# A change to a kernel

A Trainium2 kernel in raw Bass. Each change is traced through the code before it is run; then its result is given, and at the end why.

## The inputs

From the reference program:

~~~python
kernel_name = 'mk_vit_tower_cls_d2_tok_img2048_r4_7a0588'
~~~

The reference program's inputs, by name, type and shape:

~~~text
x: float32 [16, 128, 64, 2]
cls_tok: float32 [1, 1, 512]
L0_tok_log_dt: float32 [128, 2]
L0_tok_Lambda: float32 [64, 2]
L0_attn_W_in: float32 [512, 64]
L0_attn_W_fwd: float32 [64, 128]
L0_attn_W_bwd: float32 [64, 128]
L0_attn_W_out: float32 [128, 512]
L0_attn_gamma: float32 [512]
L0_attn_beta: float32 [512]
L0_ffn_gate_w: float32 [8, 512]
L0_ffn_w_gate: float32 [8, 256, 512]
L0_ffn_w_up: float32 [8, 256, 512]
L0_ffn_w_down: float32 [8, 512, 256]
L0_ffn_sh_gate: float32 [512, 512]
L0_ffn_sh_up: float32 [512, 512]
L0_ffn_sh_down: float32 [512, 512]
L0_ffn_se_gate_w: float32 [1, 512]
L1_attn_Wq: float32 [32, 512]
L1_attn_Wk: float32 [32, 512]
L1_attn_Wog: float32 [512, 512]
L1_attn_Wig: float32 [512, 512]
L1_attn_g_weight: float32 [512]
L1_ffn_gate_w: float32 [8, 512]
L1_ffn_w_gate: float32 [8, 512, 352]
L1_ffn_w_up: float32 [8, 512, 352]
L1_ffn_w_down: float32 [8, 352, 512]
L1_ffn_sw_gate: float32 [512, 1408]
L1_ffn_sw_up: float32 [512, 1408]
L1_ffn_sw_down: float32 [1408, 512]
L1_ffn_shared_gate_w: float32 [512, 1]
~~~

## The kernel

This version passes the check below. Parts that the changes do not touch are left out, as marked.

~~~python
from contextlib import ExitStack
import concourse.bass as bass
import numpy as np
from concourse import mybir
F32 = mybir.dt.float32
F32R = mybir.dt.float32r
I32 = mybir.dt.int32
U32 = mybir.dt.uint32
ALU = mybir.AluOpType
ACT = mybir.ActivationFunctionType
AX = mybir.AxisListType
P = 128
NB = 16
NH = 128
NS = 64
L = 512
D = 512
KD = D // P
T = NB + 1
NCOL = NB * NH
NTOK = NB * (NH + 1)
SEQ = NH + 1
NQ = 4
QC = 512
LN_EPS = 1e-5
SILU_SCALE = 32 ** -0.5
TB = 8
TI, TJ = 8, 64
# ... lines 29 to 33 left out
class Chain:
    def __init__(self, eng, sem, base=0):
        self.eng, self.sem, self.base, self.n = eng, sem, base, 0
    def put(self, ins):
        self.n += 1
        ins.then_inc(self.sem, 1)
    def wait(self):
        self.eng.wait_ge(self.sem, self.base + self.n)
    def link(self, ins):
        self.put(ins)
        self.wait()
# ... lines 45 to 49 left out
def is_first(i):
    return isinstance(i, int) and i == 0
def bc(ap, dim, n):
    shape = list(ap.shape)
    shape[dim] = n
    return ap.to_broadcast(shape)
class Arena:
    def __init__(self, tensor, at=0, origin=0):
        self.tensor, self.at, self.origin = tensor, at, origin
    def take(self, *shape, rows=P, dt=F32):
        size = int(np.prod(shape))
        flat = self.tensor[0:rows, self.at - self.origin:self.at - self.origin + size]
        self.at += size + size % 2
        assert self.at - self.origin <= self.tensor.shape[1], self.at
        if dt != F32:
            flat = flat.bitcast(dt)
        if len(shape) == 1:
            return flat
        names = [f"d{k}" for k in range(len(shape))]
        return flat.rearrange(f"p ({' '.join(names)}) -> p {' '.join(names)}",
                              **{n: s for n, s in zip(names[1:], shape[1:])})
def tokenizer(nc, sem, sb, ps, d, h0, hb, h_in):
    a = Arena(sb)
    HH, NG = NH // 2, 3
# ... lines 74 to 151 left out
    def vector(v):
        c = Chain(v, dch)
        v.wait_ge(par_in, 8 * 16)
        def exp_parts(x):
            X, N, R, PM, S, NI = x, en, er, ep, es, eni
# ... lines 157 to 168 left out
        c.link(v.scalar_tensor_tensor(out=dt, in0=ep, scalar=1.0, in1=es, op0=ALU.add, op1=ALU.mult))
# ... lines 170 to 175 left out
        c.link(v.scalar_tensor_tensor(out=ktf, in0=kc[:, 1, 0:NK], scalar=pos[:, 0:1], in1=kc[:, 0, 0:NK], op0=ALU.mult, op1=ALU.add))
# ... lines 177 to 184 left out
        c.link(v.scalar_tensor_tensor(out=t0, in0=t0, scalar=-MAGIC, in1=p1, op0=ALU.add, op1=ALU.subtract))
        c.put(v.tensor_scalar(p1, t0, -1.0, None, ALU.mult))
        c.link(v.tensor_scalar(q, fb, V2, None, ALU.mult))
        c.put(v.scalar_tensor_tensor(out=q, in0=fa, scalar=V3, in1=q, op0=ALU.mult, op1=ALU.add))
        c.link(v.tensor_scalar(t0, fb, V1, None, ALU.mult))
        c.link(v.scalar_tensor_tensor(out=t0, in0=fa, scalar=V2, in1=t0, op0=ALU.mult, op1=ALU.add))
# ... lines 191 to 227 left out
        c.link(v.scalar_tensor_tensor(out=em, in0=es, scalar=-1.0, in1=em, op0=ALU.add, op1=ALU.add))
# ... lines 229 to 237 left out
        c.put(v.scalar_tensor_tensor(out=xr, in0=dr, scalar=lam[:, 0:1], in1=s0, op0=ALU.mult, op1=ALU.subtract))
        c.link(v.scalar_tensor_tensor(out=xi, in0=dr, scalar=lam[:, 1:2], in1=s1, op0=ALU.mult, op1=ALU.add))
        c.put(v.tensor_tensor(s0, xr, xr, ALU.mult))
        c.link(v.tensor_tensor(s1, xi, xi, ALU.mult))
        c.link(v.scalar_tensor_tensor(out=s0, in0=s0, scalar=1e-7, in1=s1, op0=ALU.add, op1=ALU.add))
# ... lines 243 to 254 left out
        c.link(v.scalar_tensor_tensor(out=ncai, in0=ncai, scalar=-1.0, in1=ncar, op0=ALU.mult, op1=ALU.subtract))
        v.tensor_tensor(ncar, tb, ta, ALU.subtract).then_inc(tabr, 1)
        v.wait_ge(w_in, 64)
        for k in range(NHC):
# ... lines 259 to 266 left out
            for b in range(2):
                h8 = slice(k * HC + b * H8, k * HC + (b + 1) * H8)
                o8 = slice(b * H8, (b + 1) * H8)
                part = ps[:, 4:6, :].rearrange("p b (h i c) -> p (b h) i c", i=TI, c=NB)
# ... lines 271 to 273 left out
                v.tensor_tensor(U4[:, o8], U4[:, o8], part, ALU.add).then_inc(ur, 1)
# ... lines 275 to 294 left out
    def scalar(s):
# ... lines 296 to 311 left out
        for k in range(NHC):
# ... lines 313 to 317 left out
            for b in range(2):
                s.wait_ge(prod, 2 * k + b + 1)
                s.activation(ob[:, u, b * QC:(b + 1) * QC], ps[:, 2 * u + b, :], ACT.Copy).then_inc(evac, 1)
    def tensor(t):
        for k in range(NHC):
            u = k % 2
            t.wait_ge(br, 3 * k + 3)
            for b in range(2):
# ... lines 326 to 328 left out
                for h in range(H8):
                    hh = H8 * b + h
                    o = ps[:, 2 * u + b, h * TJ:(h + 1) * TJ]
                    mm = t.matmul(o, ub[:, u, hh, :], bb[:, u, hh, :], start=True, stop=True)
                mm.then_inc(prod, 1)
# ... lines 334 to 345 left out
def early(t):
    return isinstance(t, int) and t < 2
class Norm:
# ... lines 349 to 357 left out
    def closed(self, c):
        self.count += c.n
# ... lines 360 to 376 left out
    def solve_some(self, v, c, tiles, eps=LN_EPS):
# ... lines 378 to 408 left out
def scan_layer(nc, sem, sb, ps, d, h_in, g, at):
    a = Arena(sb, at)
    hb, xn, xnT, yb, ident, norm = g.h, g.xn, g.xnT, g.y, g.ident, g.norm
# ... lines 412 to 415 left out
    F = (lambda x: x.rearrange("p b s -> p (b s)"))
# ... lines 417 to 449 left out
    def vector(v):
        v.wait_ge(h_in[0], 32)
        norm.clear(v)
        c = norm.chain(v)
        for tiles in GROUPS:
            for t in tiles:
                if t % NQ == 0:
                    v.wait_ge(h_in[t // NQ], 16 if t == NB else 32)
                norm.take_stats(v, hb, t)
                c.n += 1
            norm.solve_some(v, c, tiles)
            for t in tiles:
                norm.apply(v, xn, hb, t).then_inc(xr, 1)
# ... lines 463 to 477 left out
        def y_stats(n):
            r = tile_rows(n)
            v.wait_ge(outp, YORDER.index(n) + 1)
            c.put(v.bn_stats(norm.stats[0:r, n, :], ps[0:r, y_bank(n), :]))
            stats_at[n] = c.base + c.n
        def y_mean(n):
            r = tile_rows(n)
            v.wait_ge(norm.sem, stats_at[n])
            c.put(v.bn_aggr(norm.mv[0:r, n, :], norm.stats[0:r, n, :]))
            aggr_at[n] = c.base + c.n
        def y_gamma(n):
            r = tile_rows(n)
            y = ps[0:r, y_bank(n), :]
            v.wait_ge(norm.sem, aggr_at[n])
            v.scalar_tensor_tensor(out=y if n in own else yb[0:r, n, :], in0=y, scalar=norm.mv[0:r, n, 0:1], in1=gam[0:r], op0=ALU.subtract, op1=ALU.mult).then_inc(yr, 1)
# ... lines 493 to 500 left out
        norm.newton(v, c, norm.mv[:, :, 1], 1.0, LN_EPS)
        norm.closed(c)
        y_solved.append(norm.count)
        v.wait_ge(hbr, T)
        v.wait_ge(yr, T)
        def h_own(k):
            n = own[k]
            r = tile_rows(n)
            v.scalar_tensor_tensor(out=hb[0:r, n, :], in0=ps[0:r, y_bank(n), :], scalar=norm.rstd[0:r, n:n + 1], in1=hb[0:r, n, :], op0=ALU.mult, op1=ALU.add).then_inc(hr, 1)
        def own_stats(k):
            v.wait_ge(hr, k + 1)
            norm.take_stats(v, hb, own[k])
        def lent_stats(k):
            v.wait_ge(tch, k + 1)
            norm.take_stats(v, hb, lent[k])
# ... lines 516 to 519 left out
        for k in range(FREED):
            lent_stats(k)
            what, i = todo.pop(0)
            what(i)
        for what, i in todo:
            what(i)
    def gpsimd(p):
# ... lines 527 to 535 left out
        for k, n in enumerate(lent):
# ... lines 537 to 539 left out
    def scalar(s):
# ... lines 541 to 552 left out
        s.wait_ge(norm.sem, y_solved[0])
        for n in lent:
            r = tile_rows(n)
            s.activation(yb[0:r, n, :], yb[0:r, n, :], ACT.Copy, scale=norm.rstd[0:r, n:n + 1]).then_inc(ctr, 1)
    def tensor(t):
        t.wait_ge(w_in, 3 * 16)
        def project(cols, w, bank):
            for k in range(KD):
                mm = t.matmul(ps[:, bank, 0:w], win[:, k, :], xnT[:, k, cols], start=(k == 0), stop=(k == KD - 1))
            mm.then_inc(zp, 1)
        for n in range(T):
# ... lines 564 to 567 left out
            if n == 7:
                project(slice(0, QC), QC, 2)
        t.wait_ge(tev, T)
        for q in range(1, NQ):
            project(slice(q * QC, (q + 1) * QC), QC, 2 + q)
        project(slice(NCOL, NTOK), NB, 6)
        t.wait_ge(zr, NQ + 1)
        t.wait_ge(w_fb, 16 * 7)
        def gates(c, u):
            if not early(c):
# ... lines 578 to 584 left out
        for i, n in enumerate(YORDER):
# ... lines 586 to 591 left out
    def done(sp):
        sp.wait_ge(hr, KEPT)
        sp.wait_ge(tch, FREED)
    return sync, vector, gpsimd, scalar, tensor, done
NE = 8
NTILE = (2 * NTOK + NE * (P - 1)) // P
NSLOT = NTILE * P
# ... lines 599 to 604 stand in the diff
    hb, ident, norm = g.h, g.ident, g.norm
    xn = Arena(g.low).take(T, D)
    NF = -(-F // P)
    FR = [min(P, F - P * f) for f in range(NF)]
    GW, DW = KD * 2 * F, NF * D
    EW = GW + DW
    SGW = KD * 2 * SF
    ex = g.experts[:, 0:NE * EW].rearrange("p (e w) -> p e w", e=NE)
    exg, exd = (lambda e, k, j, w: ex[:, e, k * 2 * F + j:k * 2 * F + j + w]), (lambda e, f, r: ex[0:r, e, GW + f * D:GW + (f + 1) * D])
    r = Arena(g.rounded, g.y_at, g.y_at)
    xnL = r.take(KD, NTOK)
    wrh, wrl = r.take(KD, NE + 1), r.take(KD, NE + 1)
# ... lines 617 to 631 stand in the diff
    lg, oh0, oh1, t8, mm8 = (a.take(T, NE) for _ in range(5))
    sg, m1, m2, wt = a.take(T), a.take(T), a.take(T), a.take(2, T)
    iota, iot, valid = a.take(NE), a.take(NTILE), a.take(T)
    tri, ones = xg[:, 0, 0:P], xg[:, 0, P:2 * P]
    cnt, base, incl, one8 = (a.take(NE) for _ in range(4))
    cni = a.take(NE, dt=I32)
    slot_u, pos_u, tmp_u = a.take(2, T, dt=U32), a.take(2, T, dt=U32), a.take(T, dt=U32)
    tab, idx = a.take(T, 2, 2), a.take(NTILE, 2)
    tab_u, idx_u = tab.bitcast(U32), idx.bitcast(U32)
    cmp = Arena(g.high, w.at, g.high_at).take(NTILE * NE).rearrange("p (t e) -> p t e", e=NE)
    etab = a.take(NTILE)
    eti = a.take(NTILE, dt=I32)
    xd, slots, hd = dram["xn"], dram["slots"], dram["h"]
    xd_rows, hd_rows = by_sequence(xd), by_sequence(hd)
    xr, turned, tev = sem(name + "_xn_ready"), sem(name + "_turned"), sem(name + "_xnT_ready")
    r_in, rp, sgm = sem(name + "_router_loaded"), sem(name + "_scores_and_ranks"), sem(name + "_sigmoids")
    w_in, whr, wlr = sem(name + "_weights_loaded"), sem(name + "_weights_hi"), sem(name + "_weights_lo")
    wrr, xl, scp, scr = sem(name + "_router_split"), sem(name + "_xnT_lo_ready"), sem(name + "_scoresT"), sem(name + "_scoresT_ready")
    gu, silr, mulr = sem(name + "_gate_up"), sem(name + "_silu"), sem(name + "_hidden_raw")
# ... lines 651 to 657 stand in the diff
    tx, txr = sem(name + "_rows_turned"), sem(name + "_rowsT_ready")
    eg, esr, ehr = sem(name + "_e_gate_up"), sem(name + "_e_silu"), sem(name + "_e_hidden")
    th, thr = sem(name + "_e_hidden_turned"), sem(name + "_e_hiddenT_ready")
    ed, eyr = sem(name + "_e_down"), sem(name + "_e_out_ready")
    yst = [sem(f"{name}_e_out_stored{u}") for u in range(2)]
    hst = sem(name + "_h_stored")
    def load_block(sp, name2, dst_g, dst_d, b, s):
        sp.dma_start(dst_g, d[name2 + "_gate_up"][b].rearrange("p k f -> p (k f)")).then_inc(s, 16)
        full = NF if FR[-1] == P else NF - 1
        sp.dma_start(dst_d(slice(0, P), 0, full), d[name2 + "_down"][b, 0:full * P, :].rearrange("(f p) n -> p f n", p=P)).then_inc(s, 16)
        if full < NF:
            sp.dma_start(dst_d(slice(0, FR[-1]), full, NF), d[name2 + "_down"][b, full * P:F, :].unsqueeze(1)).then_inc(s, 16)
    def load_expert(sp, e, s):
        load_block(sp, name, ex[:, e, 0:GW], lambda r, f0, f1: ex[r, e, GW + f0 * D:GW + f1 * D].rearrange("p (f n) -> p f n", n=D), e, s)
    def sync(sp):
        before(sp)
        sp.dma_start(wr, d[name + "_router"]).then_inc(r_in, 16)
        for dst, src in ((iota, d["iota8"]), (iot, d["iota_tiles"])):
# ... lines 676 to 700 left out
        sp.dma_start(idx_u, slots.rearrange("(p t) o -> p t o", t=NTILE)).then_inc(ix, 16)
        def more(b):
            sp.wait_ge(wlr, b)
            sp.wait_ge(whr, b)
            shared(b)
        with sp.Fori(3, NSH) as b:
            more(b)
# ... lines 708 to 714 stand in the diff
        sp.wait_ge(dn, NSH * T)
        for e in range(2, NE):
            load_expert(sp, e, e_in[e // 2])
        for k in range(1, NE // 2):
            sp.wait_ge(e_in[k], 2 * 16 * WD)
            sp.sem_inc(rt, 1)
    def stored(sp):
        for u in range(2):
            sp.wait_ge(yst[u], 16 * (NTILE // 2))
    def blocks(eng, body):
        pairs = (NSH - 2) // 2
# ... lines 726 to 728 left out
            body(2 * i + 2, 0)
        for b in range(2 * pairs + 1, NSH):
            body(b, b % 2)
    ACT_STEPS = [("silu", 0), ("silu", 1), ("hi", 0), ("hi", 1), ("silu", 2), ("hi", 2), ("split", 0),
                 ("silu", 3), ("hi", 3), ("silu", 4), ("hi", 4)]
    DVE_STEPS = [("early", 4), ("mul", 0), ("mul", 1), ("late", 4), ("lo", 0), ("lo", 1), ("early", 1), ("mul", 2), ("late", 1),
                 ("lo", 2), ("early", 2), ("split", 0), ("mul", 3), ("late", 2), ("lo", 3), ("early", 3), ("mul", 4), ("late", 3), ("lo", 4)]
# ... lines 736 to 756 stand in the diff
        return isinstance(b, int) and b == NSH - 1
    def vector(v):
        norm.solve(v)
        def lo(t, u):
            v.wait_ge(tev, t + 1)
            r = tile_rows(t)
            src = ps[:, u, 0:KD * r].rearrange("p (k n) -> p k n", k=KD)
            cols = slice(NCOL, NTOK) if r == NB else bass.ds(t * P, P)
            v.tensor_tensor(xnL[:, :, cols], src, xnT[:, :, cols], ALU.subtract).then_inc(xl, 1)
        def ready(t):
            norm.apply(v, xn, hb, t).then_inc(xr, 1)
        for t in range(3):
            ready(t)
        def quarter(q):
            for j in range(4):
                ready(4 * q + j + 3)
                lo(4 * q + j, j)
            if is_first(q):
                v.wait_ge(r_in, 7 * 16)
                v.wait_ge(wrr, 1)
                v.tensor_tensor(wrl, wr, wrh, ALU.subtract).then_inc(wrr, 1)
        looped(v, NQ - 1, quarter)
        ready(NB - 1)
        lo(NB - 4, 0)
        ready(NB)
        for j in range(1, 5):
            lo(NB - 4 + j, j % 4)
        def split(b, u):
            v.wait_ge(whr, b + 1)
            v.tensor_tensor(whl[:, u, 1], wraw, whl[:, u, 0], ALU.subtract).then_inc(wlr, 1)
        split(0, 0)
        c = norm.chain(v)
        c.link(v.memset(lg, 0.0))
        c.put(v.memset(sg, 0.0))
        v.wait_ge(rp, T)
        s3 = ps[:, 3, 0:T * 16].rearrange("p (t e) -> p t e", e=16)
        c.put(v.tensor_copy(lg[:, 0:NB, :], s3[:, 0:NB, 0:NE]))
        c.put(v.tensor_copy(lg[0:NB, NB, :], s3[0:NB, NB, 0:NE]))
        c.wait()
        c.put(v.tensor_copy(sg[:, 0:NB], s3[:, 0:NB, NE]))
        c.link(v.tensor_copy(sg[0:NB, NB:T], s3[0:NB, NB, NE:NE + 1]))
        io = bc(iota.unsqueeze(1), 1, T)
        wide = (lambda x: bc(x.unsqueeze(2), 2, NE))
        for m, oh in ((m1, oh0), (m2, oh1)):
            c.link(v.tensor_reduce(m, lg, AX.X, ALU.max))
            c.link(v.tensor_tensor(t8, lg, wide(m), ALU.is_ge))
            c.link(v.scalar_tensor_tensor(out=t8, in0=t8, scalar=-16.0, in1=io, op0=ALU.mult, op1=ALU.add))
            c.link(v.tensor_reduce(wt[:, 0, :], t8, AX.X, ALU.min))
            c.link(v.tensor_tensor(oh, t8, wide(wt[:, 0, :]), ALU.is_equal))
            c.link(v.scalar_tensor_tensor(out=lg, in0=oh, scalar=-3.0e38, in1=lg, op0=ALU.mult, op1=ALU.add))
        c.link(v.tensor_tensor(wt[:, 0, :], m1, m2, ALU.subtract))
        v.tensor_tensor(wt[:, 1, :], m2, m1, ALU.subtract).then_inc(rt, 1)
        for oh in (oh0, oh1):
            c.put(v.tensor_tensor(oh, oh, wide(valid), ALU.mult))
        c.wait()
# ... lines 812 to 844 stand in the diff
                    v.wait_ge(silr, b * NU + m + 1)
                    v.tensor_tensor(unit_sil(m), unit_sil(m), unit_banks(m)[1], ALU.mult).then_inc(mulr, 1)
                elif what == "lo":
                    v.wait_ge(hir, b * NU + m + 1)
                    v.tensor_tensor(unit_hid(m, 1), unit_sil(m), unit_hid(m, 0), ALU.subtract).then_inc(hidr, 1)
                elif what == "split":
                    if not is_last(b):
                        split(b + 1, 1 - u)
                elif m < NU - 1:
# ... lines 854 to 859 stand in the diff
                v.wait_ge(dn, b * T + r + 1)
                if not is_first(b):
                    v.wait_ge(acc, b * T + r + 1 - (T - 4 if m == NU - 1 else T))
                v.scalar_tensor_tensor(out=hb[0:rows, t, :], in0=ps[0:rows, 4 + r % 3, :], scalar=sg[0:rows, t:t + 1],
                                       in1=hb[0:rows, t, :], op0=ALU.mult, op1=ALU.add).then_inc(acc, 1)
        blocks(v, block)
        adds(NSH - 1, NU - 1, unit_tiles(NU - 1))
        def hidden(t, u):
            v.wait_ge(esr, t + 1)
            if not early(t):
                v.wait_ge(th, t - 1)
            v.tensor_tensor(ehid[:, u], esil[:, u], e_up(u), ALU.mult).then_inc(ehr, 1)
        def out_rows(t, u):
            v.wait_ge(ed, t + 1)
            if not early(t):
                v.wait_ge(yst[u], 16 * halves(t))
            v.tensor_scalar(ey[:, u], ps[:, 6 + u, :], idx[:, bass.ds(t, 1), 1], None, ALU.mult).then_inc(eyr, 1)
        def hidden_turned(t, u):
            v.wait_ge(th, t + 1)
            if not early(t):
# ... lines 880 to 887 left out
        hidden(NTILE - 1, 1)
        out_rows(NTILE - 2, 0)
        hidden_turned(NTILE - 1, 1)
        out_rows(NTILE - 1, 1)
# ... lines 892 to 894 left out
    def e_up(u):
        return ps[:, u, F:2 * F] if 2 * F <= QC else ps[:, 2 * u + 1, 0:F]
    def e_gate(u):
        return ps[:, u, 0:F] if 2 * F <= QC else ps[:, 2 * u, 0:F]
    def tiles_1_on(eng, body):
# ... lines 900 to 902 left out
        looped(eng, NTILE // 2 - 1, pair)
    def gpsimd(p):
        p.wait_ge(rt, ROUTED)
        p.wait_ge(zs, 16)
        p.wait_ge(sgm, 1)
        def scatter(t, u):
            r = tile_rows(t)
            for j in range(2):
                p.indirect_dma_start(out=slots, out_offset=bass.IndirectOffsetOnAxis(ap=pos_u[0:r, j, t:t + 1], axis=0),
# ... lines 912 to 915 left out
        p.wait_ge(rp, T + 1)
        for t in range(NTILE + LAG):
            if t < NTILE:
# ... lines 919 to 931 left out
    def scalar(s):
# ... lines 933 to 935 left out
        def split(b, u):
            s.wait_ge(w_in, 32 * (b + 1))
            if not (isinstance(b, int) and b < 2):
                s.wait_ge(dn, b * T - T)
            s.activation(whl[:, u, 0], wraw, ACT.Copy).then_inc(whr, 1)
        def quarter(q):
            for j in range(4):
                turn(4 * q + j, j)
            if is_first(q):
# ... lines 945 to 949 left out
        for q in range(NU):
            s.wait_ge(scp, q + 1)
            cols, w = (slice(NCOL, NTOK), NB) if q == NQ else (slice(q * QC, (q + 1) * QC), QC)
            s.activation(scT[:, cols], ps[0:NE + 1, score_bank(q), 0:w], ACT.Copy).then_inc(scr, 1)
        s.wait_ge(rt, DIFFERENCES)
        s.activation(tab[:, :, :, 1].rearrange("p t j -> p j t"), wt, ACT.Sigmoid).then_inc(sgm, 1)
        s.activation(sg, sg, ACT.Sigmoid).then_inc(sgm, 1)
        def block(b, u):
            for what, m in ACT_STEPS:
                if what == "silu":
                    s.wait_ge(gu, b * NU + m + 1)
                    if not (is_first(b) and m < 3):
                        s.wait_ge(hidr, unit_before(b, m))
                    s.activation(unit_sil(m), unit_banks(m)[0], ACT.Silu).then_inc(silr, 1)
# ... lines 964 to 970 stand in the diff
        blocks(s, block)
        def rows_turned(t, u):
            s.wait_ge(tx, t + 1)
            if not early(t):
                s.wait_ge(eg, t - 1)
            s.activation(xgT[:, u].rearrange("p k n -> p (k n)"), ps[:, 4, :], ACT.Copy).then_inc(txr, 1)
        def silu(t, u):
            s.wait_ge(eg, t + 1)
            if not early(t):
# ... lines 980 to 985 left out
        silu(NTILE - 1, 1)
    def tensor(t):
        def split_products(out, lhs, rhs, ks):
            for k in range(ks):
                for i, (x, y) in enumerate(((0, 0), (0, 1), (1, 0))):
                    mm = t.matmul(out, lhs(k, x), rhs(k, y), start=(k == 0 and i == 0),
                                  stop=(k == ks - 1 and i == 2))
            return mm
        xT = (xnT, xnL)
        wrs = (wrh, wrl)
        def scores(q):
            cols, w = (slice(NCOL, NTOK), NB) if q == NQ else (slice(q * QC, (q + 1) * QC), QC)
            split_products(ps[0:NE + 1, score_bank(q), 0:w], lambda k, p: wrs[p][:, k, :], lambda k, p: xT[p][:, k, cols], KD).then_inc(scp, 1)
# ... lines 999 to 1012 left out
        for n in range(T):
            r = tile_rows(n)
            t.wait_ge(scr, n // 4 + 1)
            cols = slice(NCOL, NTOK) if r == NB else slice(n * P, (n + 1) * P)
            t.transpose(ps[0:r, 3, 16 * n:16 * n + NE + 1], scT[:, cols], ident[0:NE + 1, 0:NE + 1]).then_inc(rp, 1)
        def ranks():
            t.wait_ge(rt, CHOICES)
            t.matmul(ps[:, 6, 64:64 + T * NE], tri, mm8.rearrange("p t e -> p (t e)"), start=True, stop=True)
            t.matmul(ps[:, 6, 256:256 + T * NE], ones, mm8.rearrange("p t e -> p e t"), start=True, stop=True).then_inc(rp, 1)
        PARTS = ((0, 0), (0, 1), (1, 0))
        def block(b, u):
            def weights(k, p, j):
                return whl[:, u, p, k * 2 * SF + j * SF:k * 2 * SF + (j + 1) * SF]
            t.wait_ge(wlr, b + 1)
            t.wait_ge(whr, b + 1)
            for m in range(1, NU):
                units = (0, 1) if m == 1 else (m,)
                for x in units:
                    if not (is_first(b) and x < 3):
                        t.wait_ge(mulr, unit_before(b, x))
                if m > 1:
                    before = [(b, u, tile) for tile in unit_tiles(m - 1)]
                elif is_first(b):
                    before = []
                else:
                    before = [(b - 1, 1 - u, tile) for tile in unit_tiles(NU - 1)]
                step = 0
                for j in range(2):
# ... lines 1041 to 1047 stand in the diff
                            step += 1
                            if before and step in (16, 20):
                                down(*before.pop(0))
                for args in before:
                    down(*args)
                if m == 1 and is_first(b):
# ... lines 1054 to 1063 stand in the diff
                t.wait_ge(acc, b * T - (1, 0, 2)[r])
            split_products(ps[0:rows, 4 + r % 3, :], lambda k, p: unit_hid(m, p)[:, j * P:j * P + rows],
                           lambda k, p: whl[:, u, p, SGW:], 1).then_inc(dn, 1)
        blocks(t, block)
        for tile in unit_tiles(NU - 1):
            down(NSH - 1, (NSH - 1) % 2, tile)
        def turn_rows(n, u):
# ... lines 1071 to 1076 left out
        def gate_up(n, u):
            e = t.value_load(eti[0:1, bass.ds(n, 1)], min_val=0, max_val=NE - 1)
            t.wait_ge(rt, e // 2 + ROUTED + 1)
            t.wait_ge(txr, n + 1)
            if not early(n):
                t.wait_ge(ehr, n - 1)
            if 2 * F <= QC:
                for k in range(KD):
                    mm = t.matmul(ps[:, u, 0:2 * F], xgT[:, u, k], exg(e, k, 0, 2 * F), start=(k == 0), stop=(k == KD - 1))
            else:
                for j in range(2):
                    for k in range(KD):
                        mm = t.matmul(ps[:, 2 * u + j, 0:F], xgT[:, u, k], exg(e, k, j * F, F), start=(k == 0), stop=(k == KD - 1))
            mm.then_inc(eg, 1)
# ... lines 1091 to 1097 left out
        def expert_down(n, u):
            e = t.value_load(eti[0:1, bass.ds(n, 1)], min_val=0, max_val=NE - 1)
            t.wait_ge(thr, n + 1)
            if not early(n):
                t.wait_ge(eyr, n - 1)
            for f in range(NF):
                mm = t.matmul(ps[:, 6 + u, :], ehT[0:FR[f], u, f, :], exd(e, f, FR[f]), start=(f == 0), stop=(f == NF - 1))
            mm.then_inc(ed, 1)
        t.wait_ge(acc, NSH * T)
# ... lines 1107 to 1116 left out
        gate_up(NTILE - 1, 1)
        expert_down(NTILE - 2, 0)
        turn_hidden(NTILE - 1, 1)
        expert_down(NTILE - 1, 1)
    return sync, vector, gpsimd, scalar, tensor, stored, ed
def gla_layer(nc, sem, sb, ps, d, hd, h_in, h_got, g, before, stored):
    hb, ident, norm = g.h, g.ident, g.norm
    KH, BL, NBL, NG = 32, 32, 4, 4
    ROWS3 = 2 * KH + NB
    xn = Arena(g.low).take(T, D)
    raw = Arena(g.gla_raw, g.y_at, g.y_at)
    wqk, wog, wig = raw.take(KD, 2 * KH), raw.take(KD, D), raw.take(KD, D)
    gw, mask = raw.take(D), raw.take(P)
    f = Arena(g.gla_rounded, raw.at, raw.at)
    wo, wi = f.take(2, KD, D), f.take(2, KD, D)
    xT = f.take(2, 2, KD, P)
    atcF, xc3, xwc3, accF = f.take(NB, P), f.take(D), f.take(D), f.take(NG * P)
    a = Arena(sb, f.at)
# ... lines 1135 to 1137 left out
    assert a.at <= g.high_at
    a = Arena(g.high, g.high_at, g.high_at)
    xg = a.take(2, KD, QC)
    sg, pb, xw, ats, junk = a.take(2, D), a.take(2, D), a.take(2, D), a.take(2, P), a.take(D)
    F = (lambda x: x.rearrange("p b s -> p (b s)"))
# ... lines 1143 to 1152 left out
    ORDER = [NB] + list(range(NB))
# ... lines 1154 to 1157 left out
    bands = [slice(KH * q, KH * q + KH) for q in range(NG)]
# ... lines 1159 to 1171 left out
    def vector(v):
        c = norm.chain(v)
        for tiles in GROUPS:
            for n in tiles:
                if n % NQ == 0:
                    v.wait_ge(h_in[n // NQ], h_got[n // NQ] + 16)
                norm.take_stats(v, hb, n)
                c.n += 1
            norm.solve_some(v, c, tiles)
            for n in tiles:
                norm.apply(v, xn, hb, n).then_inc(xr, 1)
# ... lines 1183 to 1194 left out
        for w, to in ((wog, wo), (wig, wi)):
            v.tensor_tensor(to[:, 1], w, to[:, 0], ALU.subtract).then_inc(wsp, 1)
        v.wait_ge(c3, 4)
        v.wait_ge(xr, 1)
        v.tensor_tensor(xc3[KH:KH + NB], xn[0:NB, NB, :], xc3[0:NB], ALU.subtract).then_inc(c3, 1)
# ... lines 1200 to 1202 left out
        starts = slice(1, SEQ, BL)
# ... lines 1204 to 1216 left out
        for q, band in enumerate(bands):
            for j in range(3):
                at = KH * j + NG * q
# ... lines 1220 to 1222 left out
        def low_part(j):
# ... lines 1224 to 1226 left out
            v.tensor_tensor(xT[:, j % 2, 1, :, 0:r], ps[:, TB2[j % 2], 0:KD * r].rearrange("p (k n) -> p k n", k=KD),
                            xT[:, j % 2, 0, :, 0:r], ALU.subtract).then_inc(xl, 1)
        def masked(j):
# ... lines 1230 to 1234 left out
            if n == NB:
                diag = ident[0:NB, 0:NB].rearrange("p (q b) -> p q b", b=NG)
                v.tensor_tensor(ats[0:NB, j % 2, 0:NB].rearrange("p (q b) -> p q b", b=NG), bc(ps[0:NB, AT_BANK, 0:NG].unsqueeze(1), 1, NG), diag, ALU.mult).then_inc(atr, 1)
            else:
                v.tensor_tensor(ats[:, j % 2, :], ps[:, AT_BANK, 0:P], mask, ALU.mult).then_inc(atr, 1)
        def cls_attention():
            v.wait_ge(atcr, 1)
            v.tensor_tensor(accF[2 * KH:ROWS3], ps[2 * KH:ROWS3, ACC_BANK, :], accF[2 * KH:ROWS3], ALU.subtract).then_inc(atcr, 1)
# ... lines 1243 to 1246 left out
        def cls_xw():
            v.wait_ge(xwr, 1)
            v.wait_ge(c3, 7)
            v.tensor_tensor(xwc3[KH:KH + NB], ps[0:NB, XW_BANK, :], xwc3[0:NB], ALU.subtract).then_inc(c3, 1)
# ... lines 1251 to 1259 left out
        def finish(js):
            cols = slice(js[0], js[-1] + 1)
            norm.newton(v, c, ss[:, cols], 1.0 / D, LN_EPS, cols)
            for j in js:
# ... lines 1264 to 1266 left out
                v.scalar_tensor_tensor(out=hb[0:r, n, :], in0=xn[0:r, n, :], scalar=norm.rstd[0:r, j:j + 1], in1=hb[0:r, n, :], op0=ALU.mult, op1=ALU.add).then_inc(hr, 1)
# ... lines 1268 to 1297 left out
    def scalar(s):
        s.wait_ge(w_in, 5 * 16)
        for w, to in ((wog, wo), (wig, wi)):
# ... lines 1301 to 1338 left out
        def high_part(j):
# ... lines 1340 to 1342 left out
            s.activation(xT[:, j % 2, 0, :, 0:r], ps[:, TB2[j % 2], 0:KD * r].rearrange("p (k n) -> p k n", k=KD), ACT.Copy).then_inc(tev, 1)
# ... lines 1344 to 1375 left out
    def tensor(t):
        t.wait_ge(w_in, 5 * 16)
        def project(q):
            w, bank = (NB, CLS_BANK) if q < 0 else (QC, QK_BANKS[q])
            t.wait_ge(tev, 1 if q < 0 else 4 * q + 5)
            for k in range(KD):
                mm = t.matmul(ps[0:2 * KH, bank, 0:w], wqk[:, k, :], xg16[:, k, :] if q < 0 else xg[:, q % 2, k, :], start=(k == 0), stop=(k == KD - 1))
            mm.then_inc(qk, 1)
        for i, n in enumerate(ORDER):
# ... lines 1385 to 1401 left out
        def rows_by(j, w, out, stop):
            r = rows_of(ORDER[j])
            for k in range(KD):
                for i, (x, y) in enumerate(PARTS):
                    mm = t.matmul(out[0:r], xT[:, j % 2, x, k, 0:r], w[:, y, k, :], start=(k == 0 and i == 0), stop=(stop and k == KD - 1 and i == 2))
            return mm
# ... lines 1408 to 1417 left out
        def attend(j):
# ... lines 1419 to 1421 left out
            if n == NB:
                t.wait_ge(kbr, 1)
                t.wait_ge(qkr, 2)
                mm = t.matmul(ps[0:NB, AT_BANK, 0:NG], kcz[:, 0, 0:NB], qr[:, :, 0], start=True, stop=True)
            else:
                q, b = n // NG, n % NG
                for m in range(NBL):
                    mm = t.matmul(ps[:, AT_BANK, m * BL:(m + 1) * BL], kb[bands[q], m, b, 1:SEQ], qr[bands[q], b, 1 + m * BL:1 + (m + 1) * BL], start=True, stop=True)
            mm.then_inc(ap, 1)
        def cls_scores():
            t.wait_ge(bnd, 4 * NG)
            out = ps[0:ROWS3, ACC_BANK, :].rearrange("p (b n) -> p b n", b=NG)
            for m in range(NBL):
                mm = t.matmul(out[:, :, m * BL:(m + 1) * BL], kcz[:, m, :], qr[:, :, 1 + m * BL:1 + (m + 1) * BL], start=True, stop=True)
            mm.then_inc(acp, 1)
# ... lines 1437 to 1442 left out
        def outs(j):
# ... lines 1444 to 1451 left out
            mm = t.matmul(ps[0:r, O_BANKS[u], :], ats[0:r, u, 0:r], xn[0:r, n, :], start=True, stop=last)
            if not last:
                mm = t.matmul(ps[:, O_BANKS[u], :], atcF[0:ROWS3, n, :], xc3[0:ROWS3], start=False, stop=True)
            mm.then_inc(ob, 1)
            t.wait_ge(xwr, j + 1)
            mm = t.matmul(ps[0:r, G_BANKS[u], :], ats[0:r, u, 0:r], xw[0:r, u], start=False, stop=last)
            if not last:
                mm = t.matmul(ps[:, G_BANKS[u], :], atcF[0:ROWS3, n, :], xwc3[0:ROWS3], start=False, stop=True)
            mm.then_inc(gor, 1)
# ... lines 1461 to 1465 left out
        for j in range(T):
            if j >= 1 and j + 1 < T:
                turn(j + 1)
            if j + 1 < T:
                attend(j + 1)
            gate_x(j)
            if j + 1 < T:
# ... lines 1473 to 1479 stand in the diff
HELD = T * D + P + 14 * T + 8
WORDS = 51 * 1024 - HELD - HELD % 8
class Shared:
    def __init__(self, nc, sem, held, arena):
        kept = Arena(held)
        self.h = kept.take(T, D)
        self.ident = kept.take(P)
        self.norm = Norm(kept, sem("norm_chain"))
        self.xn_at = arena.at
        self.xn = arena.take(T, D)
        self.y_at = arena.at
        self.y = arena.take(T, D)
        self.xnT = arena.take(KD, NTOK)
        self.scratch_at = arena.at
        self.h_ready = sem("h_after_scan")
        self.high_at = self.y_at + ROUNDED
    def look_through(self, nc, base):
        def over(name, start, end, dt=F32):
            return nc.alloc_sbuf_tensor_at(name, [P, end - start], dt, offset=base + 4 * start)
        self.low = over("moe_xn", self.xn_at, self.y_at)
        self.rounded = over("moe_rounded", self.y_at, self.high_at, F32R)
# ... lines 1501 to 1503 left out
        self.high = over("moe_scratch", self.high_at, WORDS)
def tower(nc, d, out):
    with ExitStack() as ctx:
        def sem(name):
            return ctx.enter_context(nc.semaphore(name))
        held = ctx.enter_context(nc.sbuf_tensor("held", [P, HELD], F32))
        base = -(-nc.sbuf_base // 32) * 32
        sb = ctx.enter_context(nc.sbuf_tensor("sb", [P, WORDS], F32))
        ps = ctx.enter_context(nc.psum_tensor("ps", [P, 8, 512], F32))
        h0 = nc.dram_tensor("tokens", (NB, NH, D), F32).ap()
        dram = {"xn": nc.dram_tensor("xn_rows", (SPARE + P, D), F32).ap(),
                "slots": nc.dram_tensor("slot_tokens", (NSLOT, 2), U32).ap(),
                "h": nc.dram_tensor("h_rows", (SPARE + P, D), F32).ap()}
        arena = Arena(sb)
        g = Shared(nc, sem, held, arena)
        g.look_through(nc, base)
# ... lines 1520 to 1523 left out
        gla = gla_layer(nc, sem, sb, ps, d, dram["h"], h_in, [32] * NQ + [16], g, lambda sp: sp.wait_ge(ffn0[6], NTILE), ffn0[5])
# ... lines 1525 to 1528 left out
        def _(sp):
# ... lines 1530 to 1536 left out
            for q in range(NQ):
                part = slice(q * NTOK // NQ, (q + 1) * NTOK // NQ)
                sp.dma_start(rows[part, :], dram["h"][part, :]).then_inc(h_out, 16)
# ... lines 1540 to 1568 left out
def laid_out(i):
    f = {k: np.asarray(v) for k, v in i.items()}
    t8 = np.arange(TB)
    k0 = np.concatenate([t8, TB * t8, TJ * t8, [0.5, 1, L // 2, L]])
# ... lines 1573 to 1579 left out
    def router(gate, shared):
        return np.concatenate([gate.T, shared.reshape(D, 1)], axis=1).reshape(KD, P, -1).transpose(1, 0, 2)
    T01 = (0, 2, 1)
    a = {
# ... lines 1584 to 1595 left out
        "ffn0_sh_down": f["L0_ffn_sh_down"].T.reshape(4, P, D),
# ... lines 1597 to 1603 left out
        "ffn1_sh_down": f["L1_ffn_sw_down"].reshape(11, P, D),
        "iota_tiles": np.arange(NTILE, dtype=np.float32),
        "valid": np.arange(T * P).reshape(T, P).T < NTOK,
        "before": np.triu(np.ones((P, P)), 1),
        "ones": np.ones((P, P)),
        "cls": np.broadcast_to(f["cls_tok"][0], (NB, D)),
# ... lines 1610 to 1616 left out
    spare = np.zeros((P, NTILE, 2), np.int32)
# ... lines 1618 to 1632 left out
~~~

## The check

Each version is built for the chip and then run in the instruction-level simulator with its race detector on. The run must end, and the outputs must be finite and agree with the reference within bounds. A version can fail by a data race, a semaphore race, a deadlock, NaN or inf, wrong values, a read of memory that it has not written, or a refusal by the build. The simulator fills memory that was never written with NaN and refuses most reads of bytes that still belong to an earlier tile.

## Change 1, to the kernel above

~~~diff
--- before.py
+++ after.py
@@ -599,6 +599,7 @@
 SPARE = NTOK
 SF = P
 NU = NQ + 1
+RC = P + NB
 def by_sequence(rows):
     return rows[0:NTOK, :].rearrange("(b s) d -> s b d", s=SEQ)
 def ffn_layer(nc, sem, sb, ps, d, dram, g, name, F, NSH, before):
@@ -617,15 +618,15 @@
     r.at = g.scratch_at - KD * NTOK
     xnT = r.take(KD, NTOK)
     whl = r.take(2, 2, SGW + D)
-    hid, hidc = r.take(2, 2, QC), r.take(2, NB)
+    hid, hidc = r.take(2, 2, QC), r.take(2, RC)
     assert r.at == g.high_at
     w = Arena(g.high, g.high_at, g.high_at)
     wraw = w.take(SGW + D)
     scT = g.high[0:NE + 1, w.at - g.high_at:w.at - g.high_at + NTOK]
-    sil, silc = w.take(2, QC), w.take(NB)
+    sil, silc = w.take(2, QC), w.take(RC)
     b = Arena(g.high, max(g.xn_at + NE * EW, g.high_at), g.high_at)
     xgT, esil, ehid, ehT = b.take(2, KD, P), b.take(2, F), b.take(2, F), b.take(2, NF, P)
-    a = Arena(g.high, max(b.at, w.at - 2 * QC - NB + NTOK), g.high_at)
+    a = Arena(g.high, max(b.at, w.at - 2 * QC - RC + NTOK), g.high_at)
     ey = a.take(2, D)
     xg = a.take(2, D)
     wr = a.take(KD, NE + 1)
@@ -651,7 +652,7 @@
     hir, hidr = sem(name + "_hidden_hi"), sem(name + "_hidden_lo")
     dn, acc = sem(name + "_down"), sem(name + "_added")
     WD = 1 + (1 if FR[-1] == P else 2)
-    DIFFERENCES, CHOICES, ROUTED = 1, 2, 3
+    DIFFERENCES, CHOICES, RANKED, ROUTED = 1, 2, 3, 4
     zs, xs, rt, scat, ix = sem(name + "_slots_cleared"), sem(name + "_xn_stored"), sem(name + "_routed"), sem(name + "_slots_filled"), sem(name + "_slots_loaded")
     e_in = [sem(f"{name}_experts_loaded{k}") for k in range(NE // 2)]
     g_in = [sem(f"{name}_rows_gathered{u}") for u in range(2)]
@@ -708,7 +709,7 @@
         sp.wait_ge(e_in[0], 2 * 16 * WD)
         sp.sem_inc(rt, 1)
         for q in range(NQ):
-            sp.wait_ge(acc, (NSH - 1) * T + unit_rank(4 * q + 3) + 1)
+            sp.wait_ge(acc, (NSH - 1) * T + max(unit_rank(t) for t in range(4 * q, 4 * q + 4)) + 1)
             sp.dma_start(hd_rows[1:SEQ, 4 * q:4 * q + 4], hb[:, 4 * q:4 * q + 4, :]).then_inc(hst, 16)
         sp.wait_ge(acc, NSH * T)
         sp.dma_start(hd_rows[0], hb[0:NB, NB, :]).then_inc(hst, 16)
@@ -736,21 +737,25 @@
     def score_bank(q):
         return 4 + q if q < NQ else 2
     def unit_cols(m):
-        return (slice(NCOL, NTOK), NB) if m == 0 else (slice((m - 1) * QC, m * QC), QC)
+        if m == 0:
+            return slice(NTOK - RC, NTOK)
+        return slice((m - 1) * QC, min(m * QC, NTOK - RC))
     def unit_tiles(m, late=None):
-        tiles = list(range(4 * (m - 1), 4 * m)) + ([NB] if m == 1 else [])
+        tiles = list(range(4 * (m - 1), min(4 * m, NB - 1))) + ([NB - 1, NB] if m == 1 else [])
         return tiles if late is None else tiles[2:] if late else tiles[:2]
     def unit_rank(tile):
-        return 4 if tile == NB else tile + (tile > 3)
+        return tile - NB + 5 if tile >= NB - 1 else tile + 2 * (tile > 3)
     def unit_banks(m):
         if m == 0:
-            return ps[:, 7, 0:NB], ps[:, 7, NB:2 * NB]
-        p = 2 * ((m - 1) % 2)
-        return ps[:, p, :], ps[:, p + 1, :]
+            return ps[:, 7, 0:RC], ps[:, 7, RC:2 * RC]
+        p, w = 2 * ((m - 1) % 2), unit_width(m)
+        return ps[:, p, 0:w], ps[:, p + 1, 0:w]
+    def unit_width(m):
+        return unit_cols(m).stop - unit_cols(m).start
     def unit_sil(m):
-        return silc if m == 0 else sil[:, m % 2]
+        return silc if m == 0 else sil[:, m % 2, 0:unit_width(m)]
     def unit_hid(m, part):
-        return hidc[:, part] if m == 0 else hid[:, m % 2, part]
+        return hidc[:, part] if m == 0 else hid[:, m % 2, part, 0:unit_width(m)]
     def unit_before(b, m):
         return b * NU + (m - 1 if m >= 3 else (1 - NU, -1, 0)[m])
     def is_last(b):
@@ -812,33 +817,38 @@
         v.tensor_tensor(mm8, oh0, oh1, ALU.add).then_inc(rt, 1)
         anew = t8.rearrange("p t e -> p (t e)").rearrange("p (e t) -> p e t", e=NE)
         upto = lg.rearrange("p t e -> p (t e)").rearrange("p (e t) -> p e t", e=NE)
-        c.link(v.memset(anew, 1.0))
-        c.put(v.memset(anew[:, :, 0], 0.0))
-        c.link(v.memset(one8, 1.0))
-        v.wait_ge(rp, T + 1)
         in_tile = ps[:, 6, 256:256 + T * NE].rearrange("p (e t) -> p e t", e=NE)
-        c.link(v.tensor_tensor_scan(upto.rearrange("p e t -> p (e t)"), anew.rearrange("p e t -> p (e t)"), ps[:, 6, 256:256 + T * NE], 0.0, ALU.mult, ALU.add))
-        c.link(v.tensor_scalar(cni, upto[:, :, T - 1], float(P - 1), None, ALU.add))
-        c.link(v.tensor_scalar(cni, cni, 7, None, ALU.arith_shift_right))
-        c.link(v.tensor_copy(cnt, cni))
-        c.link(v.tensor_tensor_scan(incl, one8, cnt, 0.0, ALU.mult, ALU.add))
-        c.link(v.tensor_tensor(base, incl, cnt, ALU.subtract))
-        c.link(v.tensor_scalar(base, base, float(P), None, ALU.mult))
-        c.link(v.tensor_tensor(upto, upto, in_tile, ALU.subtract))
-        c.link(v.tensor_tensor(upto, upto, bc(base.unsqueeze(2), 2, T), ALU.add))
-        c.link(v.tensor_tensor(mm8, ps[:, 6, 64:64 + T * NE].rearrange("p (t e) -> p t e", e=NE), upto.rearrange("p e t -> p t e"), ALU.add))
-        for j, oh in enumerate((oh0, oh1)):
-            c.link(v.tensor_tensor(t8, oh, mm8, ALU.mult))
-            c.link(v.tensor_reduce(m1, t8, AX.X, ALU.add))
-            c.link(v.tensor_copy(slot_u[:, j], m1))
-            c.link(v.tensor_scalar(tmp_u, slot_u[:, j], P - 1, None, ALU.bitwise_and))
-            c.link(v.tensor_scalar(pos_u[:, j], slot_u[:, j], 7, None, ALU.logical_shift_right))
-            c.link(v.scalar_tensor_tensor(out=pos_u[:, j], in0=tmp_u, scalar=float(NTILE), in1=pos_u[:, j], op0=ALU.mult, op1=ALU.add))
-        c.link(v.tensor_tensor(cmp, bc(iot.unsqueeze(2), 2, NE), bc(incl.unsqueeze(1), 1, NTILE), ALU.is_ge))
-        c.link(v.tensor_reduce(etab, cmp, AX.X, ALU.add))
-        v.tensor_scalar(eti, etab, float(NE - 1), None, ALU.min).then_inc(rt, 1)
-        norm.closed(c)
-        v.wait_ge(sgm, 2)
+        def segments():
+            c.link(v.memset(anew, 1.0))
+            c.put(v.memset(anew[:, :, 0], 0.0))
+            c.link(v.memset(one8, 1.0))
+            v.wait_ge(rp, T + 1)
+            c.link(v.tensor_tensor_scan(upto.rearrange("p e t -> p (e t)"), anew.rearrange("p e t -> p (e t)"), ps[:, 6, 256:256 + T * NE], 0.0, ALU.mult, ALU.add))
+            c.link(v.tensor_scalar(cni, upto[:, :, T - 1], float(P - 1), None, ALU.add))
+            c.link(v.tensor_tensor(upto, upto, in_tile, ALU.subtract))
+            v.tensor_tensor(mm8, ps[:, 6, 64:64 + T * NE].rearrange("p (t e) -> p t e", e=NE), upto.rearrange("p e t -> p t e"), ALU.add).then_inc(rt, 1)
+            c.link(v.tensor_scalar(cni, cni, 7, None, ALU.arith_shift_right))
+            c.link(v.tensor_copy(cnt, cni))
+            c.link(v.tensor_tensor_scan(incl, one8, cnt, 0.0, ALU.mult, ALU.add))
+        def slots_of():
+            c.link(v.tensor_tensor(base, incl, cnt, ALU.subtract))
+            c.link(v.tensor_scalar(base, base, float(P), None, ALU.mult))
+            v.wait_ge(rt, RANKED)
+            c.link(v.tensor_tensor(mm8, mm8, bc(base.unsqueeze(1), 1, T), ALU.add))
+            for j, oh in enumerate((oh0, oh1)):
+                c.link(v.tensor_tensor(t8, oh, mm8, ALU.mult))
+                c.link(v.tensor_reduce(m1, t8, AX.X, ALU.add))
+                c.link(v.tensor_copy(slot_u[:, j], m1))
+                c.link(v.tensor_scalar(tmp_u, slot_u[:, j], P - 1, None, ALU.bitwise_and))
+                c.link(v.tensor_scalar(pos_u[:, j], slot_u[:, j], 7, None, ALU.logical_shift_right))
+                c.link(v.scalar_tensor_tensor(out=pos_u[:, j], in0=tmp_u, scalar=float(NTILE), in1=pos_u[:, j], op0=ALU.mult, op1=ALU.add))
+            v.wait_ge(sgm, 2)
+        def tile_experts():
+            c.link(v.tensor_tensor(cmp, bc(iot.unsqueeze(2), 2, NE), bc(incl.unsqueeze(1), 1, NTILE), ALU.is_ge))
+            c.link(v.tensor_reduce(etab, cmp, AX.X, ALU.add))
+            v.tensor_scalar(eti, etab, float(NE - 1), None, ALU.min).then_inc(rt, 1)
+            norm.closed(c)
+        ROUTING = {("mul", 1): segments, ("lo", 1): slots_of, ("early", 1): tile_experts}
         def block(b, u):
             for what, m in DVE_STEPS:
                 if what == "mul":
@@ -854,6 +864,8 @@
                     adds(b, m, unit_tiles(m, what == "late"))
                 elif not is_first(b):
                     adds(b - 1, m, unit_tiles(m, what == "late"))
+                if is_first(b) and (what, m) in ROUTING:
+                    ROUTING[what, m]()
         def adds(b, m, tiles):
             for t in tiles:
                 rows, r = tile_rows(t), unit_rank(t)
@@ -964,7 +976,7 @@
                 elif what == "hi":
                     s.wait_ge(mulr, b * NU + m + 1)
                     if not (is_first(b) and m < 3):
-                        s.wait_ge(dn, b * T + (unit_rank(unit_tiles(m - 2)[3]) + 1 if m >= 3 else (5 - T, 13 - T, 0)[m]))
+                        s.wait_ge(dn, b * T + (unit_rank(unit_tiles(m - 2)[3]) + 1 if m >= 3 else (6 - T, 14 - T, 0)[m]))
                     s.activation(unit_hid(m, 0), unit_sil(m), ACT.Copy).then_inc(hir, 1)
                 elif not is_last(b):
                     split(b + 1, 1 - u)
@@ -1041,7 +1053,7 @@
                     for k in range(KD):
                         for i, (x, y) in enumerate(PARTS):
                             for unit in units:
-                                mm = t.matmul(unit_banks(unit)[j], weights(k, x, j), xT[y][:, k, unit_cols(unit)[0]],
+                                mm = t.matmul(unit_banks(unit)[j], weights(k, x, j), xT[y][:, k, unit_cols(unit)],
                                               start=(k == 0 and i == 0), stop=(k == KD - 1 and i == 2))
                                 if j == 1 and k == KD - 1 and i == 2:
                                     mm.then_inc(gu, 1)
@@ -1054,10 +1066,11 @@
                     ranks()
         def down(b, u, tile):
             rows, r = tile_rows(tile), unit_rank(tile)
-            m = 0 if tile == NB else tile // 4 + 1
-            j = 0 if tile == NB else tile % 4
+            m, j = (0, tile - NB + 1) if tile >= NB - 1 else (tile // 4 + 1, tile % 4)
             if j == 0:
                 t.wait_ge(hidr, b * NU + m + 1)
+            if is_first(b) and r == 2:
+                t.wait_ge(rt, RANKED)
             if r >= 3:
                 t.wait_ge(acc, b * T + r - 2)
             elif not is_first(b):
@@ -1473,7 +1486,7 @@
                 xw_of(j + 1)
             outs(j)
     return sync, vector, gpsimd, scalar, tensor, hr
-ROUNDED = 2 * KD * NTOK + 448 + 4 * (2 * KD * P + D) + 4 * QC + 2 * NB
+ROUNDED = 2 * KD * NTOK + 448 + 4 * (2 * KD * P + D) + 4 * QC + 2 * RC
 GLA_RAW = KD * 64 + 2 * KD * D + D + P
 GLA_ROUNDED = 2 * 2 * KD * D + 4 * KD * P + NB * P + 3 * D
 EXPERTS = NE * (KD * 2 * 352 + 3 * D)
~~~

### Trace

1. Hunks in order.
 - `RC = P + NB` = 144 is a new width.
 - `hidc`, `silc` grow from NB to RC columns; the start of `a` changes with them.
 - `RANKED` = 3 is inserted and `ROUTED` becomes 4, on semaphore `rt`.
 - The h store waits on a maximum of ranks.
 - `unit_cols`, `unit_tiles`, `unit_rank`, `unit_banks`, `unit_sil`, `unit_hid` change: unit 0 holds tiles 15 and 16, unit 4 holds tiles 12 to 14.
 - DVE routing is split into `segments`, `slots_of`, `tile_experts`, run inside block 0.
 - The "hi" waits become 6-T and 14-T.
 - The matmul's moving columns drop `[0]`.
 - `down` gets new m, j and a wait on `RANKED`.
 - `ROUNDED` grows.

2. Columns. NCOL = 2048, NTOK = 2064, so NTOK-RC = 1920. Unit 0 covers 1920..2064: tile 15 at j=0 and tile 16 at j=1 (columns 128..144 of the unit). Unit 4 covers 1536..1920, width 384, three tiles. `down` slices `unit_hid(0, p)[:, j * P:j * P + rows]`: 0:128, then 128:144. This fits. `j == 0` still falls first in each unit if tile 15 comes before 16, and `unit_tiles(1)` = [0,1,2,3,15,16]. Tile 15's j is 0, so it waits for `hidr` of unit 0. Closed.

3. Ranks. Tiles 0..3 give 0..3; 15 gives 4; 16 gives 5; 4..14 give 6..16. Order of issue is unit 1: 0,1,2,3,15,16; unit 2: 4..7 at 6..9; unit 3: 8..11 at 10..13; unit 4: 12,13,14 at 14..16. Total 17 = T. `max` for q=3 covers tiles 12..15: 14,15,16,4, so 16. For q=0 it is 3. Good.

4. Space. `hidc` adds 2*(144-16) = 256 words, and `ROUNDED` adds 2*128 = 256, so `r.at == g.high_at` still holds (`r` ends at hidc). In `g.high`, `silc` ends at w.at, and the score region `scT` starts at w.at before sil: its end is w.at - 2*QC - RC + NTOK, matching the new expression. `cmp` sits from w.at, size NTILE*NE. NTILE = (4128+1016)//128 = 40, so 320 words. The region from w.at to w.at-2QC-RC+NTOK has 2064-1024-144 = 896 words, holding 320. In SBUF the growth is at most 256 words from high_at plus 128 in w, at most 1.5 KiB per partition. `gla_layer` uses `assert a.at <= g.high_at`, loosened by the growth. Does the gain break `xg` of the gla layer in g.high? Small, with the rest hidden.

5. Does `cmp` overlap `scT`, and is it now written while still wanted? `scT` is read by the transposes before `rp` = T, which DVE waited for. `cmp` lies beyond `w.at`, clear of `sil`/`silc`. In `ffn1`, `cmp` also falls in the range of `b`: `b` starts at max(xn_at+NE*EW, high_at), unwritten until experts run. Experts 0 and 1 are loaded early; `load_expert` for e>=2 waits `dn, NSH * T`. `cmp` is done in block 0, and DVE's later adds precede that `dn`, since `down` waits on `acc`. Closed.

6. PSUM bank 7: `ps[:, 7, 0:144]` and 144:288 for unit 0. Both groups share one bank. j=0 runs to stop, then j=1 starts with `start=True`, clearing bits of the bank; the first group is complete by then, so its data stay, as the Trainium skill's PSUM page states that only bits are cleared. Units 0 and 1 interleave in different banks (7 and 0/1). Is bank 7 read by ACT Silu(0) during the next block's writes? `mulr` waits cover it. Down banks are 4 + r%3 = 4,5,6.

7. Bank 6 matters: `ranks()` writes columns 64.. and 256.. in bank 6 after m=1 of block 0. Rank 2's down writes 4+2 = bank 6 with `start=True`, columns 0..511, overwriting the ranks. `down` waits for `rt >= RANKED` at r==2 in block 0. Who makes `rt` 3? DVE: differences, choices, and the `mm8` add in `segments`. The last bank-6 reads are the scan, the `upto` subtract and that add, the first two linked before. So the wait covers all reads.

8. Is `upto` written before `cni` finished reading? `tensor_scalar(cni, upto[:, :, T-1]...)` is linked before the subtract. The `mm8` add reads `upto` after the link. It writes `mm8` while PE reads `mm8` in ranks; `rp, T+1` was waited for. `cni` shift follows linked; `base` uses `incl`. `slots_of` waits `RANKED` for `mm8`. The old base add on `upto` by e is now `mm8[p,t,e]` + base[e] via `unsqueeze(1)`: same sum. The scan over `anew`, memset 1 then 0 at t=0, is unchanged. `upto` is lg's memory and `anew` is t8's: both free by then. In `slots_of`, `t8` is rewritten after the scan finished. Good.

9. Deadlock question: DVE_STEPS for block 0 are early 4 (skipped), mul 0, mul 1, then `segments`, which waits `rp, T + 1`. `ranks()` is issued at m==1 of block 0 after its matmuls, waiting `rt, CHOICES`, incremented before the block. Closed. The trigger position: `if is_first(b) and (what, m) in ROUTING` sits after the whole if/elif chain. ("mul",1): segments; late 4 skipped; lo 0; lo 1 then `slots_of`, waiting `sgm, 2`; early 1 → adds for tiles 0,1, then `tile_experts`.

10. `sgm` 2: ACT sigmoids precede `blocks`; the first waits `rt, DIFFERENCES`. Fine. `sg` is read by adds at early 1, after `sgm` 2. PE: units m=2 in block 0 wait on nothing for x<3; at m=2, `before` = unit 1 tiles, issued at steps 16 and 20: tile 0 waits `hidr` 2, tile 1, then after the loop tile 2 with `RANKED`, satisfied by `segments` before lo. Tile 3 waits acc >= 1. Tile 15 r=4 acc >= 2, tile 16 r=5 acc >= 3, from late 1. DVE's late 1 waits dn up to 6 and follows mul 2, which needs `silr` 3, needing gu 3 from m=2.

11. In block 0, DVE order is early 1, mul 2, late 1, while PE at m=2 issues down 0,1 mid-loop, then finishes unit 2 with gu, then tiles 2, 3 (acc>=1 from early 1), 15 (acc 2). Tile 16 needs acc 3, from late 1's first add. Late 1 = [2,3,15,16]. No cycle.

12. The "hi" waits. For b≥1, m=0: hid unit 0 of block b-1 must be consumed: ranks 4,5, dn >= (b-1)T+6, i.e. bT+6-T. m=1: hid slot 1 was last used by unit 3 (ranks 10..13), so dn >= (b-1)T+14. m=2: slot 0 by unit 4, all, bT+0. For m≥3, `unit_tiles(m - 2)[3]`: m=3 tile 3, rank 3, dn >= 4, correct for unit 1; m=4 tile 7, rank 9, dn >= 10. Correct. Does b≥1 m=2 deadlock? Unit 4's downs are issued at m=1 of the next block; as before.

13. `acc` waits. DVE adds: for b≥1, `b*T+r+1 - (T-4 if m == NU-1 else T)`. This guards the RAW on `hb` from the previous block's add: add of (b,r) needs acc >= (b-1)T+r+1. For m==4 it asks bT+r+1-T+4 = (b-1)T + r+5. With r=14: (b-1)T+19 = bT+2; r=16: bT+4. Before this, bT+r adds are issued by DVE, so it is reachable (2 ≤ 14). Fine; adds for m==4 belong to b.

14. PE's `down` wait: r>=3 acc >= bT+r-2, the add of rank r-3 in the same bank: correct. For r<3 and b≥1: `acc, b*T - (1,0,2)[r]`. Ranks of last block on bank 4+r%3: bank 4 last rank 15 → acc bT-1; bank 5 rank 16 → bT; bank 6 rank 14 → bT-2. T unchanged; matches.

15. PE step 16/20 with `before` for m=1, b≥1: [12,13,14], three tiles; step counts j×KD×3 = 24; two issued inside and one after. Early 4 = tiles[:2] = 12,13; late 4 = [14]. In early 4 of block b (adds of b-1), precedes mul 0. Tile 14, rank 16, needs acc (b-1)T+14... satisfied by rank 13's add in late 3. Late 4 comes after mul 0, mul 1, which need gu from units 0 and 1: PE issues those before the post-loop down. Fine. At step 16 j=1 has begun; tile 12 waits acc rank 11 from late 3 (first two), DVE late 3 precedes lo 4, and late 3 needs downs of unit 3 issued at m=4. Closed.

16. `whl` reuse: ACT split waits `dn, b*T - T`. `rt` counts: DVE 4 increments, `ROUTED` = 4, then sp adds `sem_inc(rt,1)` possibly before DVE's. Is that a hazard? `sp.wait_ge(e_in[0], ...)` then `sem_inc(rt, 1)`: sp must be ordered after DVE's 4. Formerly routing finished before DVE entered block 0. Now sp increments after the Fori to NSH, and after `more` waits `wlr, b` and `whr, b` for b=NSH-1 at most; `wlr` of NSH-1 requires DVE split in block NSH-3 or later, after `tile_experts`' issue when NSH-3≥0 … In block 0 the split(1) step is after early 1, so `wlr` ≥ 2 follows `tile_experts` on DVE. b=3 waits `wlr` 3. Before that, `sp` loads slots `idx_u`, which depend on the scatter after `ROUTED`. Order holds.

17. The increments inside DVE: `slots_of` waits `RANKED`; gpsimd waits `ROUTED`, after `tile_experts`. The `pos_u` links precede that increment. The `sgm` wait for gpsimd is 1. But gpsimd may also be needed by sp before block 0 moves: sp's `idx_u` load waits for the scatter, then `more(3)` loads. DVE block 0 and 1 need only weights 0..2, loaded earlier by hidden lines 676 to 700. PE in block 0 does not need the scatter. No cycle.

18. `norm.closed(c)` runs inside `tile_experts`, traced once, in block 0 as a Python integer if `blocks` calls body(0, 0) statically; lines 726 to 728 are left out, yet `pairs` starting at 2*i+2 and the existing `is_first(b)` imply static block 0. `c.link` waits have absolute values; no other user of `norm.sem` in adds.

19. Tile 15's columns: xnT tile 15 and the low part are all made before the block matmuls; `xnL` ready. Transposed scores unit q order is separate (`NU`, `score_bank`), unaffected: score uses its own cols. `looped` unchanged. `valid` and `iot` operands keep their loads.

20. Stale reads: `sil[:, m % 2, 0:w]`, width 384 for m=4, written and read at equal width. `silc` overlaps `scT` memory: Silu(0) in block 0 writes after `rp`? scT is read by transposes on PE, before block matmuls in PE order; ACT waits gu ≥ 1, after those. Closed.

21. Forecast. The riskiest access is rank 2's down into bank 6 over the rank counts; `t.wait_ge(rt, RANKED)` closes it, following all three DVE reads. No printed line fails; the remaining doubt lies in hidden space totals and neighbours.

Verdict before the run: it passes the check (chance of passing: 77 in 100).

### Result

The version passed the check.

## Why change 1 passed

A near version failed with a data race:

~~~text
RaceCondition: Single-core race (core 0)
WRITE(held) without proper synchronization with prior op READ(held) that updates ffn0_h_stored to 64, but this WRITE only waited on ffn0_h_stored >= 0. The prior op is SDMA packets on HWDGE queue of SP (qSPDynamicHW) engines 0,1,2,3,4,5,6,7,8,9,10,11,12,13,14,15 (#171 on engine 0).
Prior Instruction I-269 :  SP DMACopy wait:S[ffn0_added]>=56 out=[dt.float32@h_rows_set+793088:[[512, 128], [66048, 4], [1, 512]]] in=[dt.float32@held_set+6144:[[9078, 128], [512, 4], [1, 512]]] queue=qSPDynamicHW mode=Copy oob_is_err=True cce_op=AluOpType.bypass single_packet=False ant_dge_precooked=True  update:S[ffn0_h_stored]+=16
[cut]
~~~

From that version to this one:

~~~diff
--- before.py
+++ after.py
@@ -710,5 +710,5 @@
         sp.sem_inc(rt, 1)
         for q in range(NQ):
-            sp.wait_ge(acc, (NSH - 1) * T + unit_rank(4 * q + 3) + 1)
+            sp.wait_ge(acc, (NSH - 1) * T + max(unit_rank(t) for t in range(4 * q, 4 * q + 4)) + 1)
             sp.dma_start(hd_rows[1:SEQ, 4 * q:4 * q + 4], hb[:, 4 * q:4 * q + 4, :]).then_inc(hst, 16)
         sp.wait_ge(acc, NSH * T)
~~~

The regrouping moves tile 15 into unit 0 at rank 4, while tiles 12 to 14 take ranks 14 to 16. Among tiles 12 to 15 the last one by index is therefore added first. The loop's last store (q=3) reads `hb[:, 4 * q:4 * q + 4, :]`, so it needs all four adds. The line that holds is `max(unit_rank(t) for t in range(4 * q, 4 * q + 4)) + 1`: for q=3 it waits for 51 + 17 = 68.

The near version kept `unit_rank(4 * q + 3) + 1`, which gives 51 + 5 = 56, exactly the message's `S[ffn0_added]>=56`; so NSH is 4 in `ffn0`. Its source offset 6144 is 12 × 512, the start of tile 12, and 64 is the fourth store's count. The later write to `held` is cut off; it is likely a Vector add into tile 12, 13 or 14. Nothing orders such an add after the store's read.

The old grouping was safe with the last index because rank rose with the tile number inside each group. The deciding rule comes from the code and the message: a store's threshold must cover the highest rank among the tiles it reads.

The trace in hindsight. Step 3 decided it: ranks 14, 15, 16 and 4, "so 16". It did not say that a wait on rank 4 would race, and step 21 ranked the bank 6 wait above it.

Step 15 is false in "tile 12 waits acc rank 11 from late 3 (first two)": `early` takes `tiles[:2]`, so rank 11 (tile 9) is added in early 3; late 3 adds ranks 12 and 13. The no-cycle result stands, since early 3 comes sooner.

Steps 17 and 18 rested on left-out lines (early weight loads, the static first block), and step 4 left the space total open. The pass settles these for the build and the simulator; a run on a chip is not run.

To carry over. When a change reorders the work units that finish parts of a buffer, recompute each store's counter threshold as the maximum completion rank over all parts it reads, not the rank of the highest index.
